# A change to a kernel

A Trainium2 kernel in Tile. Each change is traced through the code before it is run; then its result is given, and at the end why.

## The inputs

From the reference program:

~~~python
kernel_name = 'mk_flamingo_gated_d2_seqx_r4_493b93'
~~~

The reference program's inputs, by name, type and shape:

~~~text
x: float32 [4, 512, 512]
ctx_2048: float32 [4, 512, 512]
g_xattn: float32 [2]
g_ffn: float32 [2]
L0_xattn_wq: float32 [512, 512]
L0_xattn_bq: float32 [512]
L0_xattn_wkv: float32 [1024, 512]
L0_xattn_bkv: float32 [1024]
L0_xattn_wp: float32 [512, 512]
L0_xattn_bp: float32 [512]
L0_ffn_gate_w: float32 [512, 8]
L0_ffn_w1: float32 [8, 512, 448]
L0_ffn_w2: float32 [8, 448, 512]
L0_ffn_w3: float32 [8, 512, 448]
L0_ffn_sw1: float32 [512, 448]
L0_ffn_sw2: float32 [448, 512]
L0_ffn_sw3: float32 [512, 448]
L0_ffn_expert_bias: float32 [8]
L1_xattn_ln_w: float32 [512]
L1_xattn_ln_b: float32 [512]
L1_xattn_wq: float32 [2048, 512]
L1_xattn_wq_scale: float32 []
L1_xattn_q_in_scale: float32 [512]
L1_xattn_wqx: float32 [2048, 512]
L1_xattn_wqx_scale: float32 []
L1_xattn_qx_in_scale: float32 [512]
L1_xattn_wk: float32 [1024, 512]
L1_xattn_wk_scale: float32 []
L1_xattn_k_in_scale: float32 [512]
L1_xattn_wv: float32 [1024, 512]
L1_xattn_wv_scale: float32 []
L1_xattn_v_in_scale: float32 [512]
L1_xattn_w_kv_x: float32 [2048, 512]
L1_xattn_qln_w: float32 [128]
L1_xattn_qln_b: float32 [128]
L1_xattn_kln_w: float32 [128]
L1_xattn_kln_b: float32 [128]
L1_xattn_qxln_w: float32 [128]
L1_xattn_qxln_b: float32 [128]
L1_xattn_kxln_w: float32 [128]
L1_xattn_kxln_b: float32 [128]
L1_xattn_wproj: float32 [512, 4096]
L1_xattn_proj_w_scale: float32 []
L1_xattn_proj_in_scale: float32 []
L1_xattn_proj_smooth: float32 [4096]
L1_ffn_w_gate_up: float32 [2816, 512]
L1_ffn_w_down: float32 [512, 1408]
L1_ffn_norm_weight: float32 [512]
~~~

## The kernel

This version passes the check below. Parts that the changes do not touch are left out, as marked.

~~~python
import math
from contextlib import ExitStack
from functools import partial
import concourse.bass as bass
import concourse.tile as tile
from concourse import mybir
from concourse.bass import ts
from concourse.masks import make_identity
from concourse._compat import with_exitstack
F32 = mybir.dt.float32
BF = mybir.dt.bfloat16
F32R = mybir.dt.float32r
# ... lines 13 to 16 left out
AX = mybir.AxisListType
PSUM = bass.MemoryType.PSUM
P = 128
B, S, D = 4, 512, 512
T = B * S
NT = T // P
TB = S // P
KC = D // P
EPS = 1e-5
# ... lines 26 to 28 left out
E, HID, HC = 8, 448, 112
NHC = HID // HC
SLOTS = (2 * T + E * (P - 1)) // P
G, HPG, D1 = 8, 2, 128
FP8_MAX = 448.0
NP = G // 2
HP = 2 * HPG
F, FCH = 1408, 352
NF = F // P
_COLS = [
# ... lines 39 to 43 left out
_ROWS = [
# ... lines 45 to 48 left out
    out, at = {}, 0
# ... lines 50 to 53 left out
COLS, NCOLS = _offsets(_COLS)
ROWS, NROWS = _offsets(_ROWS)
class Kernel:
    def __init__(self, ctx, tc, a, out):
        self.tc, self.nc, self.a, self.out = tc, tc.nc, a, out
        self.flip = 0
        nc = self.nc
        const = ctx.enter_context(tc.tile_pool(name="const", bufs=1))
        self.const = const
        self.small = ctx.enter_context(tc.tile_pool(name="small", bufs=4))
        self.x = const.tile([P, NT, D], F32, name="x_res")
        xv = a["x"].rearrange("(n p) d -> p n d", p=P)
        self.pcol = const.tile([P, NCOLS], F32, name="pcol_sb")
        self.rows = const.tile([P, NROWS], F32, name="rows_sb")
        nc.sync.dma_start(self.pcol, a["pcol"])
        nc.sync.dma_start(self.rows, a["rows"].partition_broadcast(P))
        for b in range(B):
            nc.sync.dma_start(self.x[:, ts(b, TB), :], xv[:, ts(b, TB), :])
        self.ident = const.tile([P, P], F32, name="ident")
        make_identity(nc, self.ident)
        self.identb = const.tile([P, P], BF, name="identb")
        nc.vector.tensor_copy(self.identb, self.ident)
        self.ones = const.tile([P, P], F32, name="ones")
        nc.gpsimd.memset(self.ones, 1.0)
        self.neghalf = const.tile([P, 8], F32, name="neghalf")
        nc.gpsimd.memset(self.neghalf, -0.5)
        self.tg = const.tile([P, 4], F32, name="tg")
        nc.scalar.activation(self.tg, self.row("gates"), AF.Tanh)
    def col(self, name):
        lo, hi = COLS[name]
        return self.pcol[:, lo:hi]
    def row(self, name):
        lo, hi = ROWS[name]
        return self.rows[:, lo:hi]
# ... lines 88 to 102 left out
    def layernorm(self, pairs):
        nc, n = self.nc, len(pairs)
        mv = self.small.tile([P, n, 2], F32, tag="ln_mv")
        for i, (_, src) in enumerate(pairs):
            st = self.small.tile([P, 6], F32, tag="ln_st")
            nc.vector.bn_stats(st, src)
            nc.vector.bn_aggr(mv[:, i, :], st)
        rstd = self.small.tile([P, n], F32, tag="ln_rstd")
        self.rsqrt_eps(rstd, mv[:, :, 1], n)
        for i, (dst, src) in enumerate(pairs):
            nc.vector.tensor_scalar(
                dst, src, mv[:, i, 0:1], rstd[:, i : i + 1], ALU.subtract, ALU.mult
            )
    def int8_scales(self, s, r, amax):
        nc = self.nc
        nc.vector.tensor_scalar(s, amax, 1.0 / 127.0, 1e-8, ALU.mult, ALU.max)
        nc.vector.reciprocal(r, s)
    def absmax(self, out, src):
        self.nc.vector.tensor_reduce(out, src, AX.X, ALU.max, apply_absolute_value=True)
    def round_codes(self, out, src, r, tmp):
        nc = self.nc
        nc.vector.tensor_scalar(tmp, src, r, MAGIC, ALU.mult, ALU.add)
        nc.vector.tensor_scalar(out, tmp, -MAGIC, None, ALU.add)
    def round_e4m3(self, out, y, e, c, t):
        nc = self.nc
        nc.vector.tensor_scalar(e, y.bitcast(U16), 0x7F80, None, ALU.bitwise_and)
# ... lines 129 to 139 stand in the diff
    def later(self, ticks, step):
        self.due.setdefault(self.now + ticks, []).append(step)
    def fill(self, steps, every):
        self.steps, self.every = list(steps), every
    def tick(self):
        for step in self.due.pop(self.now, []):
            step()
        if self.steps and self.now % self.every == 0:
            self.steps.pop(0)()
        self.now += 1
    def fill_all(self):
        while self.steps:
            self.steps.pop(0)()
# ... lines 153 to 155 left out
def xattn_int8(k):
    nc, tc, a = k.nc, k.tc, k.a
    HG = KC
    with ExitStack() as ctx:
        wpool = ctx.enter_context(tc.tile_pool(name="a_w", bufs=1))
        p1 = ctx.enter_context(tc.tile_pool(name="a_1", bufs=1))
        p2 = ctx.enter_context(tc.tile_pool(name="a_2", bufs=2))
        p4 = ctx.enter_context(tc.tile_pool(name="a_4", bufs=4))
        p5 = ctx.enter_context(tc.tile_pool(name="a_5", bufs=5))
        p6 = ctx.enter_context(tc.tile_pool(name="a_6", bufs=6))
        dram = ctx.enter_context(
            tc.tile_pool(name="a_d", bufs=2, space=bass.MemoryType.DRAM)
        )
        ps_m = ctx.enter_context(tc.tile_pool(name="a_psm", bufs=2, space=PSUM))
        ps_s = ctx.enter_context(tc.tile_pool(name="a_pss", bufs=2, space=PSUM))
        ps_t = ctx.enter_context(tc.tile_pool(name="a_pst", bufs=2, space=PSUM))
        ps_o = ctx.enter_context(tc.tile_pool(name="a_pso", bufs=2, space=PSUM))
        scale = 1.0 / math.sqrt(DH0)
# ... lines 174 to 186 left out
        k.slots = tc.dram_tile([SLOTS * P, D], F32, name="slots_in")
# ... lines 188 to 191 left out
        def coded_weight(name):
            am = k.small.tile([P, KC], F32, tag="w_am")
            ws = []
# ... lines 195 to 202 left out
            codes = p1.tile([P, KC, D], BF, tag="a_xc", name=f"codes_{name}")
# ... lines 204 to 207 left out
                pt = ps_m.tile([P, D], BF, tag="ps_m", name=f"ptw_{name}{ic}")
# ... lines 209 to 212 left out
        wqT, sq = coded_weight("wq")
# ... lines 214 to 217 left out
        pb = ps_m.tile([P, D], F32, tag="ps_m", name="sp_rows")
# ... lines 219 to 237 left out
        def prepare(b):
            ctxT = ctxTs.pop(b)
# ... lines 240 to 244 left out
            def codes():
                xns = [
                    p6.tile([P, D], F32, tag="a_tmp", name=f"a_xn{b}_{t}") for t in range(TB)
                ]
                k.layernorm([(xn, k.x[:, b * TB + t, :]) for t, xn in enumerate(xns)])
                am = k.small.tile([P, TB], F32, tag="x_am")
                for t, xn in enumerate(xns):
                    k.absmax(am[:, t : t + 1], xn)
                rx = k.small.tile([P, TB], F32, tag="x_r")
                k.int8_scales(sx, rx, am)
                for t, xn in enumerate(xns):
                    k.round_codes(xc[:, t, :], xn, rx[:, t : t + 1], xn)
            def value(t):
                pv = ps_m.tile([P, D], F32, tag="ps_m")
# ... lines 259 to 265 left out
                pt = ps_m.tile([P, S], BF, tag="ps_m")
# ... lines 267 to 270 left out
                pb = ps_m.tile([P, S], F32, tag="ps_m")
# ... lines 272 to 282 left out
                pk = ps_m.tile([P, S], F32, tag="ps_m")
# ... lines 284 to 292 left out
                pq = ps_m.tile([P, S], F32, tag="ps_m")
# ... lines 294 to 304 left out
        def attend(line, b, oc, qk, of, batch):
# ... lines 306 to 326 left out
            def turn(h, qt):
                half = qt // 2
                if qt % 2 == 0:
                    got["pT", h, half] = p6.tile(
# ... lines 331 to 337 left out
            def weigh(half):
                pTs = [got.pop(("pT", h, half)) for h in range(4)]
                po = ps_o.tile([P, 2 * P], F32, tag="ps_o")
# ... lines 341 to 347 left out
            def codes(qt):
                pt = ps_m.tile([P, D], F32, tag="ps_m")
                for c in range(KC):
                    nc.tensor.transpose(pt[:, ts(c, P)], batch["oT", c][:, ts(qt, P)], k.ident)
                rs = k.small.tile([P, H0], F32, tag="a_rs")
                nc.vector.reciprocal(rs, sums[:, qt, :])
                o = p6.tile([P, D], F32, tag="a_tmp")
                nc.vector.tensor_tensor(
                    o.rearrange("p (h d) -> p h d", d=DH0),
                    pt.rearrange("p (h d) -> p h d", d=DH0),
                    rs[:, :, None].to_broadcast([P, H0, DH0]),
                    ALU.mult,
                )
                am = k.small.tile([P, 1], F32, tag="o_am")
                k.absmax(am, o)
                so = k.small.tile([P, 1], F32, tag="o_s")
                ro = k.small.tile([P, 1], F32, tag="o_r")
                k.int8_scales(so, ro, am)
                c8 = p2.tile([P, D], BF, tag="a_oc")
                k.round_codes(c8, o, ro, o)
                got["c8", qt] = c8, so
            def project(qt):
                c8, so = got.pop(("c8", qt))
                pt = ps_m.tile([P, D], BF, tag="ps_m")
# ... lines 372 to 375 left out
                pp = ps_m.tile([P, D], F32, tag="ps_m")
# ... lines 377 to 397 left out
        line = Line()
        of, steps = prepare(0)
        qk, more = heads(0, 0, of)
        for step in steps + more:
            step()
        for b in range(B):
            batch = {}
            for oc in range(HG):
                now, now_of = qk, of
                if oc + 1 < HG:
                    qk, steps = heads(b, oc + 1, of)
                elif b + 1 < B:
                    load_ctx(b + 1)
                    of, steps = prepare(b + 1)
                    qk, more = heads(b + 1, 0, of)
                    steps = steps + more
                else:
                    steps = []
                line.fill(steps, 1)
# ... lines 417 to 429 stand in the diff
        ps_o = ctx.enter_context(tc.tile_pool(name="m_pso", bufs=2, space=PSUM))
        rows_in = k.slots
        rows_out = tc.dram_tile([SLOTS * P, D], F32, name="slots_out")
        w13 = [p1.tile([P, KC, 2, HID], F32, name=f"m_w13_{j}") for j in range(2)]
        w2 = [p1.tile([HC, NHC, D], F32, name=f"m_w2_{j}") for j in range(2)]
        def load_shared():
            nc.sync.dma_start(w13[1], a["sw13"])
            nc.sync.dma_start(w2[1], a["sw2"])
        gw = p1.tile([P, KC, E], F32, name="gate_w")
        nc.sync.dma_start(gw, a["gate_w"].rearrange("(c p) e -> p c e", p=P))
        load_shared()
# ... lines 441 to 448 left out
        iota_s = iota([1, SLOTS], "iota_s", [[1, SLOTS]])
        before = p1.tile([P, P], F32, name="before")
        nc.gpsimd.affine_select(
            before, k.ones, pattern=[[1, P]], compare_op=ALU.is_gt, fill=0.0, base=0,
            channel_multiplier=-1,
        )
        csum = [p1.tile([P, 8 + NT, E], F32, name=f"csum{j}") for j in range(2)]
        esum = [p1.tile([P, 4 + E], F32, name=f"esum{j}") for j in range(2)]
        for j in range(2):
            nc.gpsimd.memset(csum[j], 0.0)
            nc.gpsimd.memset(esum[j], 0.0)
# ... lines 460 to 470 stand in the diff
                pt = ps_m.tile([P, S], F32, tag="ps_m")
                for t in range(TB):
                    nc.tensor.transpose(pt[:, ts(t, P)], xn[b][:, t, ts(c, P)], k.ident)
                k.evac(xT[b][:, c, :], pt)
            pg = ps_m.tile([P, TB, E], F32, tag="ps_m")
            for t in range(TB):
                for c in range(KC):
                    nc.tensor.matmul(
                        pg[:, t, :], lhsT=xT[b][:, c, ts(t, P)], rhs=gw[:, c, :],
                        start=(c == 0), stop=(c == KC - 1),
# ... lines 481 to 487 stand in the diff
                for half, pp in enumerate((pu, pw)):
                    for c in range(KC):
                        nc.tensor.matmul(
                            pp, lhsT=w13[1][:, c, half, ts(m, HC)], rhs=xT[b][:, c, :],
                            start=(c == 0), stop=(c == KC - 1),
                        )
                sl = p4.tile([P, S], F32, tag="m_row", name=f"m_sl{b}_{m}")
                nc.scalar.activation(sl[:HC], pu, AF.Silu)
                nc.vector.tensor_tensor(h[:, m, :], sl[:HC], pw, ALU.mult)
            for t in range(TB):
                po = ps_o.tile([P, D], F32, tag="ps_o")
                for m in range(NHC):
                    nc.tensor.matmul(
                        po, lhsT=h[:, m, ts(t, P)], rhs=w2[1][:, m, :],
                        start=(m == 0), stop=(m == NHC - 1),
# ... lines 503 to 510 stand in the diff
            return p1.tile([P, NT, E], F32, name=name)
        def by_token(name):
            return p1.tile([P, NT], F32, name=name)
        mx = by_token("r_mx")
        nc.vector.tensor_reduce(mx, lg, AX.X, ALU.max)
        sc = by_expert("r_sc")
        nc.vector.tensor_tensor(sc, lg, bc(mx), ALU.subtract)
        nc.scalar.activation(sc, sc, AF.Exp)
        sm = by_token("r_sm")
        nc.vector.tensor_reduce(sm, sc, AX.X, ALU.add)
        nc.vector.reciprocal(sm, sm)
        nc.vector.tensor_tensor(sc, sc, bc(sm), ALU.mult)
        sel = by_expert("r_sel")
        nc.vector.tensor_tensor(
            sel, sc, k.row("e_bias")[:, None, :].to_broadcast([P, NT, E]), ALU.add
        )
        iota_b = iota8[:, None, :].to_broadcast([P, NT, E])
        hots = []
        for r in range(2):
# ... lines 530 to 534 left out
            first = by_token(f"r_first{r}")
# ... lines 536 to 543 left out
        pt = ps_m.tile([P, 2, NT, E], F32, tag="ps_m", name="r_counts")
# ... lines 545 to 547 left out
        src = 0
# ... lines 549 to 562 left out
        src = 0
# ... lines 564 to 582 left out
        for r, hot in enumerate(hots):
# ... lines 584 to 586 left out
            nc.vector.tensor_reduce(pos, at, AX.X, ALU.add)
            posi = p1.tile([P, NT], I32, name=f"r_posi{r}")
            nc.vector.tensor_copy(posi, pos)
            where.append(posi)
            nc.vector.tensor_tensor(at, hot, sc, ALU.mult)
            s = by_token(f"r_s{r}")
            nc.vector.tensor_reduce(s, at, AX.X, ALU.add)
            score.append(s)
        def at_rows(of, r, n):
            return bass.IndirectOffsetOnAxis(ap=where[r][:, n : n + 1], axis=0)
        scatters = []
        for n in range(NT):
            for r in range(2):
                row = p4.tile([P, D], F32, tag="m_row", name=f"m_row{n}_{r}")
                nc.vector.tensor_scalar(
                    row, xn[n // TB][:, n % TB, :], score[r][:, n : n + 1], None, ALU.mult
                )
                scatters.append(
                    nc.gpsimd.indirect_dma_start(rows_in, at_rows(where, r, n), row, None).ins
# ... lines 606 to 611 stand in the diff
                owners[:, s : s + 1], engines=(mybir.EngineType.SP,), min_val=0, max_val=E - 1,
                skip_runtime_bounds_check_because="it is at most E - 1 by construction",
# ... lines 614 to 621 stand in the diff
                    mybir.DependencyInfo(mybir.DependencyClass.Sync, mybir.DependencyReason.DATA),
                    reason="any of them may write a row of the slot",
                )
            got["work", s] = work
        def load_down(s):
            nc.sync.dma_start(w2[s % 2], a["w2"][got["e", s]], cond=got["new", s])
        def turn_in(s):
            work = got["work", s]
            pt = ps_m.tile([P, KC, P], F32, tag="ps_m")
            for c in range(KC):
                nc.tensor.transpose(pt[:, c, :], work[:, 0, ts(c, P)], k.ident)
            k.evac(work[:, 1, :].rearrange("p (c t) -> p c t", c=KC), pt)
        def up(s):
            work, w = got["work", s], w13[s % 2]
            pu = ps_h.tile([P, HID], F32, tag="ps_h")
            pw = ps_h.tile([P, HID], F32, tag="ps_h")
            for c in range(KC):
                for half, pp in enumerate((pu, pw)):
                    nc.tensor.matmul(
                        pp, lhsT=work[:, 1, ts(c, P)], rhs=w[:, c, half, :],
                        start=(c == 0), stop=(c == KC - 1),
                    )
            nc.scalar.activation(work[:, 2, 0:HID], pu, AF.Silu)
            nc.vector.tensor_tensor(work[:, 2, 0:HID], work[:, 2, 0:HID], pw, ALU.mult)
        def turn_hidden(s):
            work = got["work", s]
            pt = ps_m.tile([P, NHC, P], F32, tag="ps_m")
            for m in range(NHC):
                nc.tensor.transpose(pt[:HC, m, :], work[:, 2, ts(m, HC)], k.ident)
            k.evac(work[:HC, 3, :].rearrange("p (c t) -> p c t", c=NHC), pt[:HC])
        def down(s):
            work, w = got.pop(("work", s)), w2[s % 2]
            po = ps_o.tile([P, D], F32, tag="ps_o")
            for m in range(NHC):
                nc.tensor.matmul(
                    po, lhsT=work[:HC, 3, ts(m, P)], rhs=w[:, m, :],
                    start=(m == 0), stop=(m == NHC - 1),
# ... lines 659 to 665 stand in the diff
        turn_in(0)
        up(0)
        turn_in(1)
        for s in range(SLOTS):
            if s + 1 < SLOTS:
                up(s + 1)
            turn_hidden(s)
            if s + 2 < SLOTS:
                load(s + 2)
                turn_in(s + 2)
# ... lines 676 to 711 stand in the diff
        nc.gpsimd.tensor_tensor(hl[:, 1, :], raw, hl[:, 0, :].bitcast(F32), ALU.subtract)
        nc.sync.dma_start(to, hl.bitcast(F32))
    def fetch(pool, of):
        raw = pool.tile([P, 512], F32, tag="s_raw")
        nc.sync.dma_start(raw, of)
        return raw
# ... lines 718 to 745 stand in the diff
        p2 = ctx.enter_context(tc.tile_pool(name="g_2", bufs=2))
        p3 = ctx.enter_context(tc.tile_pool(name="g_3", bufs=3))
        p4 = ctx.enter_context(tc.tile_pool(name="g_4", bufs=4))
        p5 = ctx.enter_context(tc.tile_pool(name="g_5", bufs=5))
        p6 = ctx.enter_context(tc.tile_pool(name="g_6", bufs=6))
        ps_p = ctx.enter_context(tc.tile_pool(name="g_psp", bufs=2, space=PSUM))
        ps_s = ctx.enter_context(tc.tile_pool(name="g_pss", bufs=2, space=PSUM))
# ... lines 753 to 763 stand in the diff
            ws2[name] = p1.tile([P, 1], F32, name=f"{name}2")
            nc.vector.tensor_tensor(ws2[name], ws[name], ws[name], ALU.mult)
            nc.vector.tensor_scalar(ws2[name], ws2[name], 1.0 / D1, None, ALU.mult)
# ... lines 767 to 801 stand in the diff
                w = p6.tile([P, 2, 512], F32R, tag="g_w", name=f"g_w{source}{tag}_{c}")
                nc.sync.dma_start(w.bitcast(F32), scratch[source][i, :, c])
                made.append(w)
# ... lines 805 to 822 stand in the diff
            kT = p2.tile([P, 2, S], F32, tag="g_kT", name=f"g_kT{tag}")
            v = p2.tile([P, TB, 2 * D1], F32, tag="g_v", name=f"g_v{tag}")
            got = {}
            def multiply_q(t):
                if t == 0:
                    got["q"] = load_w("qx" if src else "q", i, tag)
                pq = ps_p.tile([P, HP, D1], F32, tag="ps_p")
                for c in range(KC):
                    for half in range(2):
                        nc.tensor.matmul(
                            pq, lhsT=sources[1 if src else 0][:, c, ts(t, P)],
                            rhs=got["q"][c][:, half, :],
                            start=(c == 0 and half == 0), stop=(c == KC - 1 and half == 1),
                        )
                hn = p5.tile([P, HP, D1], F32, tag="g_tmp")
                normalised(pq, HP, "wqx_s" if src else "wq_s", hn)
                got["hq", t] = hn
            def turn_q(t):
                hn = got.pop(("hq", t))
                pt = ps_t.tile([P, HP, P], F32, tag="ps_t")
                for h in range(HP):
                    nc.tensor.transpose(pt[:, h, :], hn[:, h, :], k.ident)
                n = "qxln" if src else "qln"
                nc.scalar.activation(
                    qT[:, :, ts(t, P)], pt, AF.Identity,
                    scale=k.col(f"{n}_w"), bias=k.col(f"{n}_b"),
# ... lines 849 to 898 stand in the diff
            got, codes = {}, []
            wp = []
            for h in range(HP):
                w = p4.tile([P, 2, 512], F32R, tag="g_wp", name=f"g_wp{b}_{i}_{src}_{h}")
                nc.sync.dma_start(w.bitcast(F32), scratch["proj"][i, src, h])
                wp.append(w)
            def scores(n, h, qt):
                pss = ps_s.tile([P, S], F32, tag="ps_s")
                nc.tensor.matmul(
                    pss, lhsT=qT[:, h, ts(qt, P)], rhs=kT[:, h // HPG, :], start=True, stop=True
                )
                nm = k.small.tile([P, 1], F32, tag="nm")
                nc.vector.tensor_reduce(nm, pss, AX.X, ALU.max, negate=True)
                p = p3.tile([P, S], F32, tag="g_p")
                sm = k.small.tile([P, 1], F32, tag="g_sm")
                nc.scalar.activation(p, pss, AF.Exp, bias=nm, accum_out=sm)
                rs = k.small.tile([P, 1], F32, tag="g_rs")
                nc.vector.reciprocal(rs, sm)
                nc.gpsimd.tensor_scalar(p, p, rs, 1.0, ALU.mult, ALU.mult)
                got[n] = p
            def turn(n, h, qt):
                if qt == 0:
                    got["pT"] = p3.tile([P, TB, S], F32, tag="g_pT", name=f"g_pT{b}_{i}_{src}_{h}")
                p = got.pop(n)
                pt = ps_t.tile([P, TB, P], F32, tag="ps_t")
                for c in range(TB):
                    nc.tensor.transpose(pt[:, c, :], p[:, ts(c, P)], k.ident)
                k.evac(got["pT"][:, :, ts(qt, P)], pt)
                if qt == TB - 1:
                    got["full", h] = got.pop("pT")
            def weigh(h):
                pT = got.pop(("full", h))
                po = ps_o.tile([P, S], F32, tag="ps_o")
                for c in range(TB):
                    nc.tensor.matmul(
                        po, lhsT=v[:, c, ts(h // HPG, D1)], rhs=pT[:, c, :],
                        start=(c == 0), stop=(c == TB - 1),
# ... lines 936 to 942 stand in the diff
                for h, cq in enumerate(codes):
                    for half in range(2):
                        nc.tensor.matmul(
                            po, lhsT=cq[:, ts(t, P)], rhs=wp[h][:, half, :],
                            start=(h == 0 and half == 0), stop=(h == HP - 1 and half == 1),
                        )
                xt = k.x[:, b * TB + t, :]
                nc.vector.scalar_tensor_tensor(xt, po, gain, xt, ALU.mult, ALU.add)
            units = [(h, qt) for h in range(HP) for qt in range(TB)]
            for n, (h, qt) in enumerate(units):
                line.later(2, partial(turn, n, h, qt))
                if qt == TB - 1:
                    line.later(3, partial(weigh, h))
                if n == len(units) - 1:
                    for t in range(TB):
                        line.later(6 + t, partial(project_out, t))
# ... lines 959 to 967 stand in the diff
            now, steps = qkv, []
            if n + 1 < len(units):
                nb, ni, nsrc = units[n + 1]
                if nb != b:
                    sources, steps = tokens(nb)
                qkv, more = project_in(nb, ni, nsrc, sources)
                steps = steps + more
            line.fill(steps, 1)
# ... lines 976 to 989 stand in the diff
    out = k.out.rearrange("(n p) d -> p n d", p=P)
    with ExitStack() as ctx:
        p1 = ctx.enter_context(tc.tile_pool(name="f_1", bufs=1))
        p2 = ctx.enter_context(tc.tile_pool(name="f_2", bufs=2))
        ps_t = ctx.enter_context(tc.tile_pool(name="f_pst", bufs=2, space=PSUM))
        ps_g = ctx.enter_context(tc.tile_pool(name="f_psg", bufs=4, space=PSUM))
        ps_o = ctx.enter_context(tc.tile_pool(name="f_pso", bufs=2, space=PSUM))
        norm_w = k.spread(p1, "norm_w")
        def ternary(name, n, cols):
            codes = p1.tile([P, n, cols], BF, name=f"codes_{name}")
            inv = p1.tile([P, 1], F32, name=f"inv_{name}")
            part = p1.tile([P, n], F32, name=f"part_{name}")
            raws = []
            for i in range(n):
                w = p1.tile([P, cols], F32, tag=f"raw_{name}{i}", name=f"raw_{name}{i}")
                nc.sync.dma_start(w, a[name][:, i, :])
                nc.vector.tensor_reduce(
                    part[:, i : i + 1], w, AX.X, ALU.add, apply_absolute_value=True
                )
                raws.append(w)
# ... lines 1010 to 1041 left out
        def enter(n):
            xt = k.x[:, n, :]
            xn = p2.tile([P, D], F32, tag="t_xn")
# ... lines 1045 to 1060 left out
        def widen(xcT, dq):
            hid = p2.tile([P, F], F32, tag="t_hid")
            for j in range(F // FCH):
                pg = ps_g.tile([P, FCH], F32, tag="ps_g")
                pu = ps_g.tile([P, FCH], F32, tag="ps_g")
                for ps, c0 in ((pg, j * FCH), (pu, F + j * FCH)):
                    for c in range(KC):
                        nc.tensor.matmul(
                            ps, lhsT=xcT[:, ts(c, P)], rhs=wg[:, c, c0 : c0 + FCH],
# ... lines 1070 to 1080 left out
        def leave(n, hc, dq2):
# ... lines 1082 to 1088 left out
            po = ps_o.tile([P, D], F32, tag="ps_o")
            for f in range(NF):
                nc.tensor.matmul(
                    po, lhsT=hcT[:, f, :], rhs=wd[:, f, :],
                    start=(f == 0), stop=(f == NF - 1),
                )
            y = p2.tile([P, D], F32, tag="t_y")
            nc.vector.scalar_tensor_tensor(y, po, dq2, xt, ALU.mult, ALU.add)
            nc.sync.dma_start(out[:, n, :], y)
        coded, hidden = enter(0), None
        for n in range(NT):
            now, before = coded, hidden
            if n + 1 < NT:
                coded = enter(n + 1)
            hidden = widen(*now)
            if before is not None:
                leave(n - 1, *before)
        leave(NT - 1, *hidden)
@with_exitstack
def kernel_body(ctx: ExitStack, tc: tile.TileContext, a: dict, out: bass.AP):
# ... lines 1109 to 1116 stand in the diff
    i = {name: np.asarray(v) for name, v in inputs.items()}
    x1, xf = "L1_xattn_", "L1_ffn_"
    def cols(v, n):
        return v.reshape(n, P).T
    where = {
        "bq": (i["L0_xattn_bq"], 4), "bk": (i["L0_xattn_bkv"][:D], 4),
        "ln_w": (i[x1 + "ln_w"], 4), "ln_b": (i[x1 + "ln_b"], 4),
        "q_in": (i[x1 + "q_in_scale"], 4), "qx_in": (i[x1 + "qx_in_scale"], 4),
        "k_in": (i[x1 + "k_in_scale"], 4), "v_in": (i[x1 + "v_in_scale"], 4),
        "smooth": (i[x1 + "proj_smooth"], 32),
    }
    for h in ("q", "qx", "k", "kx"):
        for s in ("w", "b"):
            where[f"{h}ln_{s}"] = (i[f"{x1}{h}ln_{s}"], 1)
    pcol = np.concatenate([cols(*where[name]) for name, _ in _COLS], axis=1)
    row = {
        "e_bias": i["L0_ffn_expert_bias"],
        "gates": np.concatenate([i["g_xattn"], i["g_ffn"]]),
        "wq_s": i[x1 + "wq_scale"], "wqx_s": i[x1 + "wqx_scale"], "wk_s": i[x1 + "wk_scale"],
        "wv_s": i[x1 + "wv_scale"], "pw_s": i[x1 + "proj_w_scale"],
        "pin_s": i[x1 + "proj_in_scale"],
    }
    rows = np.concatenate([row[name].reshape(-1) for name, _ in _ROWS])
# ... lines 1140 to 1147 left out
    w_kvx = np.concatenate([lin(wkvx[: G * D1]), lin(wkvx[G * D1 :])], axis=3)
# ... lines 1149 to 1182 left out
~~~

## The check

Each version is built for the chip and then run in the instruction-level simulator with its race detector on. The run must end, and the outputs must be finite and agree with the reference within bounds. A version can fail by a data race, a semaphore race, a deadlock, NaN or inf, wrong values, a read of memory that it has not written, or a refusal by the build. The simulator fills memory that was never written with NaN and refuses most reads of bytes that still belong to an earlier tile. Tile gives a tile its slot at its first write; tiles of one tag take their slots in the order in which the code first writes them, while other ready work may be reordered; a deadlock over slots is found when the kernel is built.

## Change 1, to the kernel above

~~~diff
--- before.py
+++ after.py
@@ -129,11 +129,56 @@
         nc.vector.tensor_scalar(c, e.bitcast(BF), 2.0**-6, 1.5 * 2.0**20, ALU.max, ALU.mult)
         nc.gpsimd.tensor_tensor(t, y, c, ALU.add)
         nc.gpsimd.tensor_tensor(out, t, c, ALU.subtract)
+    def normalised(self, hn, ps, heads, sq, ws=None, ws2=None):
+        nc = self.nc
+        nc.scalar.activation(sq, ps, AF.Square)
+        ss = self.small.tile([P, heads], F32, tag="g_ss")
+        nc.vector.tensor_reduce(ss, sq, AX.X, ALU.add)
+        nc.vector.tensor_scalar(ss, ss, ws2 or 1.0 / D1, EPS, ALU.mult, ALU.add)
+        rstd = self.small.tile([P, heads], F32, tag="g_rstd")
+        nc.gpsimd.tensor_tensor(rstd, ss, self.neghalf[:, :heads], ALU.pow)
+        if ws is not None:
+            nc.vector.tensor_scalar(rstd, rstd, ws, None, ALU.mult)
+        nc.vector.tensor_tensor(
+            hn, ps, rstd[:, :, None].to_broadcast([P, heads, D1]), ALU.mult
+        )
     def row_of(self, ps, vec):
         nc = self.nc
         diag = self.small.tile([P, P], F32, tag="diag")
         nc.gpsimd.tensor_scalar(diag, self.ident, vec, 1.0, ALU.mult, ALU.mult)
         nc.tensor.matmul(ps, lhsT=self.ones, rhs=diag, start=True, stop=True)
+class Codes:
+    def __init__(self, k, pool):
+        nc = k.nc
+        self.k, self.pool = k, pool
+        lo, hi = COLS["q_in"][0], COLS["smooth"][1]
+        self.rin = pool.tile([P, hi - lo], F32, name="r_in")
+        nc.vector.reciprocal(self.rin, k.pcol[:, lo:hi])
+    def place(self, i, dtype, name):
+        return self.pool.tile([P, KC, S], dtype, tag=f"g_xq{i}", name=name)
+    def tokens(self, b, new_xn, new_tmp, new_ps, pool):
+        k, nc = self.k, self.k.nc
+        xq = [self.place(i, F32R, f"g_xq{i}_{b}") for i in range(4)]
+        got = {}
+        def norm():
+            xn = new_xn(b)
+            k.layernorm([(xn[:, t, :], k.x[:, b * TB + t, :]) for t in range(TB)])
+            k.layernorm([(xn[:, t, :], xn[:, t, :]) for t in range(TB)])
+            got["xn"] = xn
+        def codes(c):
+            xn = got["xn"]
+            pt = new_ps()
+            for t in range(TB):
+                nc.tensor.transpose(pt[:, ts(t, P)], xn[:, t, ts(c, P)], k.ident)
+            lnT = new_tmp()
+            nc.vector.tensor_scalar(
+                lnT, pt, k.col("ln_w")[:, c : c + 1], k.col("ln_b")[:, c : c + 1],
+                ALU.mult, ALU.add,
+            )
+            for i in range(4):
+                j = i * KC + c
+                fp8_codes(k, pool, new_tmp(), xq[i][:, c, :], lnT, self.rin[:, j : j + 1])
+        return xq, [norm] + [partial(codes, c) for c in range(KC)]
 class Line:
     def __init__(self):
         self.now, self.due, self.steps, self.every = 0, {}, [], 1
@@ -417,13 +462,13 @@
                 attend(line, b, oc, now, now_of, batch)
                 line.fill_all()
         line.drain()
-def moe(k, split):
+def moe(k, split, codes8, scratch):
     nc, tc, a = k.nc, k.tc, k.a
     with ExitStack() as ctx:
         p1 = ctx.enter_context(tc.tile_pool(name="m_1", bufs=1))
         p2 = ctx.enter_context(tc.tile_pool(name="m_2", bufs=2))
         p4 = ctx.enter_context(tc.tile_pool(name="m_4", bufs=4))
-        p7 = ctx.enter_context(tc.tile_pool(name="m_7", bufs=7))
+        p6 = ctx.enter_context(tc.tile_pool(name="m_6", bufs=6))
         ps = ctx.enter_context(tc.tile_pool(name="m_s", bufs=2))
         ps_m = ctx.enter_context(tc.tile_pool(name="m_psm", bufs=2, space=PSUM))
         ps_h = ctx.enter_context(tc.tile_pool(name="m_psh", bufs=4, space=PSUM))
@@ -460,11 +505,8 @@
         xT, xn = [], []
         lg = p1.tile([P, NT, E], F32, name="logits")
         for b in range(B):
-            xn.append(p7.tile([P, TB, D], F32, tag="m_big", name=f"m_xn{b}"))
-            if b < 2:
-                xT.append(p7.tile([P, KC, S], F32, tag="m_big", name=f"m_xT{b}"))
-            else:
-                xT.append(p1.tile([P, KC, S], F32, name=f"m_xT{b}"))
+            xn.append(p6.tile([P, TB, D], F32, tag="m_big", name=f"m_xn{b}"))
+            xT.append(codes8.place(b, F32, f"m_xT{b}"))
         for b in range(B):
             k.layernorm([(xn[b][:, t, :], k.x[:, b * TB + t, :]) for t in range(TB)])
             for c in range(KC):
@@ -481,7 +523,7 @@
                     )
             k.evac(lg[:, ts(b, TB), :], pg)
         def shared(b):
-            h = p7.tile([HC, NHC, S], F32, tag="m_big", name=f"m_h{b}")
+            h = p6.tile([HC, NHC, S], F32, tag="m_big", name=f"m_h{b}")
             for m in range(NHC):
                 pu = ps_h.tile([HC, S], F32, tag="ps_h")
                 pw = ps_h.tile([HC, S], F32, tag="ps_h")
@@ -503,8 +545,6 @@
                     )
                 xt = k.x[:, b * TB + t, :]
                 nc.vector.scalar_tensor_tensor(xt, po, k.tg[:, 2:3], xt, ALU.mult, ALU.add)
-        shared(0)
-        shared(1)
         def bc(col):
             return col[:, :, None].to_broadcast([P, NT, E])
         def by_expert(name):
@@ -606,6 +646,8 @@
                 )
                 tc.declare_no_dep(scatters[-1], group="scatter", reason="rows are distinct")
                 tc.add_to_no_dep_group("scatter", scatters[-1])
+        for b in range(B):
+            shared(b)
         got = {}
         def load(s):
             e = got["e", s] = nc.values_load(
@@ -614,8 +656,9 @@
             )
             got["new", s] = None if s < 2 else e != got["e", s - 2]
             nc.sync.dma_start(w13[s % 2], a["w13"][e], cond=got["new", s])
-            work = p7.tile([P, 4, D], F32, tag="m_big", name=f"m_work{s}")
-            rows = nc.sync.dma_start(work[:, 0, :], rows_in[ts(s, P), :])
+        def load_rows(s):
+            work = p6.tile([P, 4, D], F32, tag="m_big", name=f"m_work{s}")
+            rows = nc.scalar.dma_start(work[:, 0, :], rows_in[ts(s, P), :])
             for scatter in scatters:
                 tc.add_manual_dep(
                     rows.ins, scatter.name,
@@ -659,7 +702,9 @@
                 )
             y = p4.tile([P, D], F32, tag="m_row", name=f"m_y{s}")
             nc.scalar.activation(y, po, AF.Copy, scale=k.tg[:, 2:3])
-            nc.sync.dma_start(rows_out[ts(s, P), :], y)
+            nc.scalar.dma_start(rows_out[ts(s, P), :], y)
+        for s in range(4):
+            load_rows(s)
         for s in range(2):
             load(s)
             load_down(s)
@@ -676,36 +721,93 @@
             down(s)
             if s + 2 < SLOTS:
                 load_down(s + 2)
+            if s + 4 < SLOTS:
+                load_rows(s + 4)
             for _ in range(-(-len(split) // (SLOTS - s))):
                 split.pop(0)(ps)
-        load_shared()
-        shared(2)
-        shared(3)
-        for n in range(NT):
+        ctxT = []
+        for b in range(B):
+            ctxT.append(p6.tile([P, KC, S], F32, tag="m_big", name=f"m_ctxT{b}"))
+            nc.sync.dma_start(
+                ctxT[b], a["ctxT"][:, ts(b, S)].rearrange("(c p) t -> p c t", p=P)
+            )
+        kaff = p1.tile([P, 2], F32, name="kx_affine")
+        for j, name in enumerate(("kxln_w", "kxln_b")):
+            nc.vector.tensor_scalar(
+                kaff[:, j : j + 1], k.col(name), 1.0 / math.sqrt(D1), None, ALU.mult
+            )
+        def fetch(n):
             for r in range(2):
                 y = p4.tile([P, D], F32, tag="m_row", name=f"m_got{n}_{r}")
                 nc.gpsimd.indirect_dma_start(y, None, rows_out, at_rows(where, r, n))
                 xt = k.x[:, n, :]
                 nc.vector.tensor_tensor(xt, xt, y, ALU.add)
+        def context(i):
+            w = p6.tile([P, KC, 512], F32, tag="m_big", name=f"m_wx{i}")
+            nc.sync.dma_start(w, a["w_kvx"][i])
+            for c in range(KC):
+                centred(k, w[:, c, 0:256], 2)
+            for b in range(B):
+                kv = p6.tile([P, 2, 2 * S], F32, tag="m_big", name=f"m_kv{i}_{b}")
+                kT = kv[:, 0, :].rearrange("p (h s) -> p h s", h=2)
+                v = kv[:, 1, :].rearrange("p (t d) -> p t d", t=TB)
+                for t in range(TB):
+                    pk = ps_h.tile([P, 2 * 2, D1], F32, tag="ps_h")
+                    for c in range(KC):
+                        nc.tensor.matmul(
+                            pk, lhsT=ctxT[b][:, c, ts(t, P)], rhs=w[:, c, :],
+                            start=(c == 0), stop=(c == KC - 1),
+                        )
+                    hn = p4.tile([P, 2, 2, D1], F32, tag="m_row", name=f"m_hn{i}_{b}_{t}")
+                    k.normalised(hn[:, 0], pk[:, 0:2, :], 2, hn[:, 1])
+                    nc.scalar.copy(v[:, t, :].rearrange("p (h d) -> p h d", d=D1), pk[:, 2:4, :])
+                    pt = ps_m.tile([P, 2, P], F32, tag="ps_m")
+                    for h in range(2):
+                        nc.tensor.transpose(pt[:, h, :], hn[:, 0, h, :], k.ident)
+                    nc.vector.tensor_scalar(
+                        kT[:, :, ts(t, P)], pt, kaff[:, 0:1], kaff[:, 1:2], ALU.mult, ALU.add
+                    )
+                nc.sync.dma_start(scratch["kx"][b, i], kv)
+                yield
+        def new_xn(b):
+            return p6.tile([P, TB, D], F32, tag="m_big", name=f"g_xn{b}")
+        def new_tmp():
+            return p4.tile([P, S], F32, tag="m_row", name="m_tmp")
+        def new_ps():
+            return ps_m.tile([P, S], F32, tag="ps_m", name="m_ps")
+        for n in range(TB):
+            fetch(n)
+        first, steps = codes8.tokens(0, new_xn, new_tmp, new_ps, p2)
+        rest = list(range(TB, NT))
+        n = 0
+        for i in range(NP):
+            for _ in context(i):
+                n += 1
+                if n >= 3 and steps:
+                    steps.pop(0)()
+                elif rest:
+                    for _ in range(2):
+                        if rest:
+                            fetch(rest.pop(0))
+        return first
+def centred(k, w, heads):
+    nc = k.nc
+    wv = w.rearrange("p (h d) -> p h d", d=D1)
+    m = k.small.tile([P, heads], F32, tag="s_mean")
+    nc.vector.tensor_reduce(m, wv, AX.X, ALU.add)
+    nc.vector.tensor_scalar(m, m, -1.0 / D1, None, ALU.mult)
+    nc.vector.tensor_tensor(wv, wv, m[:, :, None].to_broadcast([P, heads, D1]), ALU.add)
 def split_weights(k):
     nc, tc, a = k.nc, k.tc, k.a
     s = {
         "q": tc.dram_tile([NP, P, KC, 2, 512], F32, name="s_q"),
         "qx": tc.dram_tile([NP, P, KC, 2, 512], F32, name="s_qx"),
         "kv": tc.dram_tile([NP, P, KC, 2, 512], F32, name="s_kv"),
-        "kvx": tc.dram_tile([NP, P, KC, 512], F32, name="s_kvx"),
+        "kx": tc.dram_tile([B, NP, P, 2, 2 * S], F32, name="s_kx"),
         "proj": tc.dram_tile([NP, 2, HP, P, 2, 512], F32, name="s_proj"),
     }
     def scaled(out, raw, name, c):
         nc.vector.tensor_scalar(out, raw, k.col(name)[:, c : c + 1], None, ALU.mult)
-    def centred(pool, w, heads):
-        wv = w.rearrange("p (h d) -> p h d", d=D1)
-        m = k.small.tile([P, heads], F32, tag="s_mean")
-        nc.vector.tensor_reduce(m, wv, AX.X, ALU.add)
-        nc.vector.tensor_scalar(m, m, -1.0 / D1, None, ALU.mult)
-        nc.vector.tensor_tensor(
-            wv, wv, m[:, :, None].to_broadcast([P, heads, D1]), ALU.add
-        )
     def halves(pool, raw, to):
         hl = pool.tile([P, 2, 512], F32R, tag="s_hl")
         nc.scalar.copy(hl[:, 0, :], raw)
@@ -718,28 +820,24 @@
     def query(name, i, c, pool):
         raw = fetch(pool, a[f"w_{name}"][i, :, c, :])
         scaled(raw, raw, f"{name}_in", c)
-        centred(pool, raw, HP)
+        centred(k, raw, HP)
         halves(pool, raw, s[name][i, :, c])
     def key_value(i, c, pool):
         raw = fetch(pool, a["w_kv"][i, :, c, :])
         scaled(raw[:, 0:256], raw[:, 0:256], "k_in", c)
         scaled(raw[:, 256:512], raw[:, 256:512], "v_in", c)
-        centred(pool, raw[:, 0:256], 2)
+        centred(k, raw[:, 0:256], 2)
         halves(pool, raw, s["kv"][i, :, c])
-    def key_value_x(i, c, pool):
-        raw = fetch(pool, a["w_kvx"][i, :, c, :])
-        centred(pool, raw[:, 0:256], 2)
-        nc.sync.dma_start(s["kvx"][i, :, c], raw)
     def project(i, src, h, pool):
         halves(pool, fetch(pool, a["w_proj"][i, src, h]), s["proj"][i, src, h])
     steps = []
     for i in range(NP):
         for name in ("q", "qx"):
             steps += [partial(query, name, i, c) for c in range(KC)]
-        steps += [partial(f, i, c) for f in (key_value, key_value_x) for c in range(KC)]
+        steps += [partial(key_value, i, c) for c in range(KC)]
         steps += [partial(project, i, src, h) for src in range(2) for h in range(HP)]
     return s, steps
-def xattn_fp8(k, scratch):
+def xattn_fp8(k, scratch, codes8, sources):
     nc, tc, a = k.nc, k.tc, k.a
     with ExitStack() as ctx:
         p1 = ctx.enter_context(tc.tile_pool(name="g_1", bufs=1))
@@ -753,11 +851,7 @@
         ps_t = ctx.enter_context(tc.tile_pool(name="g_pst", bufs=2, space=PSUM))
         ps_o = ctx.enter_context(tc.tile_pool(name="g_pso", bufs=2, space=PSUM))
         scale = 1.0 / math.sqrt(D1)
-        lo, hi = COLS["q_in"][0], COLS["smooth"][1]
-        rin = p1.tile([P, hi - lo], F32, name="r_in")
-        nc.vector.reciprocal(rin, k.pcol[:, lo:hi])
-        one = p1.tile([P, 1], F32, name="g_one")
-        nc.vector.memset(one, 1.0)
+        rin = codes8.rin
         ws, ws2 = {}, {}
         for name in ("wq_s", "wqx_s", "wk_s"):
             ws[name] = k.row(name)
@@ -767,35 +861,17 @@
         gain = p1.tile([P, 1], F32, name="out_gain")
         nc.vector.tensor_tensor(gain, k.row("pin_s"), k.row("pw_s"), ALU.mult)
         nc.vector.tensor_tensor(gain, gain, k.tg[:, 1:2], ALU.mult)
-        kaff = p1.tile([P, 4], F32, name="k_affine")
-        for i, name in enumerate(("kln_w", "kln_b", "kxln_w", "kxln_b")):
+        kaff = p1.tile([P, 2], F32, name="k_affine")
+        for i, name in enumerate(("kln_w", "kln_b")):
             nc.vector.tensor_scalar(kaff[:, i : i + 1], k.col(name), scale, None, ALU.mult)
+        def new_xn(b):
+            return p3.tile([P, TB, D], F32, tag="g_pT", name=f"g_xn{b}")
+        def new_tmp():
+            return p5.tile([P, S], F32, tag="g_tmp", name="g_tmp")
+        def new_ps():
+            return ps_p.tile([P, S], F32, tag="ps_p", name="g_ps")
         def tokens(b):
-            ctxT = p1.tile([P, KC, S], F32, tag="g_ctxT", name=f"g_ctxT{b}")
-            nc.sync.dma_start(ctxT, a["ctxT"][:, ts(b, S)].rearrange("(c p) t -> p c t", p=P))
-            xq = [
-                p1.tile([P, KC, S], F32R, tag=f"g_xq{i}", name=f"g_xq{i}_{b}") for i in range(4)
-            ]
-            got = {}
-            def norm():
-                xn = p3.tile([P, TB, D], F32, tag="g_pT", name=f"g_xn{b}")
-                k.layernorm([(xn[:, t, :], k.x[:, b * TB + t, :]) for t in range(TB)])
-                k.layernorm([(xn[:, t, :], xn[:, t, :]) for t in range(TB)])
-                got["xn"] = xn
-            def codes(c):
-                xn = got["xn"]
-                pt = ps_p.tile([P, S], F32, tag="ps_p")
-                for t in range(TB):
-                    nc.tensor.transpose(pt[:, ts(t, P)], xn[:, t, ts(c, P)], k.ident)
-                lnT = p5.tile([P, S], F32, tag="g_tmp")
-                nc.vector.tensor_scalar(
-                    lnT, pt, k.col("ln_w")[:, c : c + 1], k.col("ln_b")[:, c : c + 1],
-                    ALU.mult, ALU.add,
-                )
-                for i in range(4):
-                    j = i * KC + c
-                    fp8_codes(k, p2, p5, xq[i][:, c, :], lnT, rin[:, j : j + 1])
-            return (*xq, ctxT), [norm] + [partial(codes, c) for c in range(KC)]
+            return codes8.tokens(b, new_xn, new_tmp, new_ps, p2)
         def load_w(source, i, tag):
             made = []
             for c in range(KC):
@@ -805,18 +881,7 @@
             return made
         def normalised(ps, heads, w_scale, hn):
             sq = p5.tile([P, heads, D1], F32, tag="g_tmp")
-            nc.scalar.activation(sq, ps, AF.Square)
-            ss = k.small.tile([P, heads], F32, tag="g_ss")
-            nc.vector.tensor_reduce(ss, sq, AX.X, ALU.add)
-            mul = ws2[w_scale] if w_scale else 1.0 / D1
-            nc.vector.tensor_scalar(ss, ss, mul, EPS, ALU.mult, ALU.add)
-            rstd = k.small.tile([P, heads], F32, tag="g_rstd")
-            nc.gpsimd.tensor_tensor(rstd, ss, k.neghalf[:, :heads], ALU.pow)
-            if w_scale:
-                nc.vector.tensor_scalar(rstd, rstd, ws[w_scale], None, ALU.mult)
-            nc.vector.tensor_tensor(
-                hn, ps, rstd[:, :, None].to_broadcast([P, heads, D1]), ALU.mult
-            )
+            k.normalised(hn, ps, heads, sq, ws[w_scale], ws2[w_scale])
         def project_in(b, i, src, sources):
             tag = f"{b}_{i}_{src}"
             qT = p2.tile([P, HP, S], F32, tag="g_qT", name=f"g_qT{tag}")
@@ -849,50 +914,36 @@
                 )
             def multiply_kv(t):
                 pk = ps_p.tile([P, 2 * 2, D1], F32, tag="ps_p")
-                if src:
-                    if t == 0:
-                        got["kv"] = []
-                        for half in range(2):
-                            w = p6.tile([P, 2, 512], F32, tag="g_w", name=f"g_wx{tag}_{half}")
-                            nc.sync.dma_start(w, scratch["kvx"][i, :, ts(half, 2)])
-                            got["kv"] += [w[:, 0, :], w[:, 1, :]]
+                if t == 0:
+                    got["kv"] = load_w("kv", i, tag)
+                for half, of in ((0, 2), (1, 3)):
                     for c in range(KC):
-                        nc.tensor.matmul(
-                            pk, lhsT=sources[4][:, c, ts(t, P)], rhs=got["kv"][c],
-                            start=(c == 0), stop=(c == KC - 1),
-                        )
-                else:
-                    if t == 0:
-                        got["kv"] = load_w("kv", i, tag)
-                    for half, of in ((0, 2), (1, 3)):
-                        for c in range(KC):
-                            for part in range(2):
-                                nc.tensor.matmul(
-                                    pk[:, ts(half, 2), :], lhsT=sources[of][:, c, ts(t, P)],
-                                    rhs=got["kv"][c][:, part, ts(half, 256)],
-                                    start=(c == 0 and part == 0),
-                                    stop=(c == KC - 1 and part == 1),
-                                )
+                        for part in range(2):
+                            nc.tensor.matmul(
+                                pk[:, ts(half, 2), :], lhsT=sources[of][:, c, ts(t, P)],
+                                rhs=got["kv"][c][:, part, ts(half, 256)],
+                                start=(c == 0 and part == 0),
+                                stop=(c == KC - 1 and part == 1),
+                            )
                 hn = p5.tile([P, 2, D1], F32, tag="g_tmp")
-                normalised(pk[:, 0:2, :], 2, None if src else "wk_s", hn)
+                normalised(pk[:, 0:2, :], 2, "wk_s", hn)
                 got["hk", t] = hn
                 vt = v[:, t, :].rearrange("p (h d) -> p h d", d=D1)
-                if src:
-                    nc.scalar.copy(vt, pk[:, 2:4, :])
-                else:
-                    nc.scalar.activation(vt, pk[:, 2:4, :], AF.Copy, scale=k.row("wv_s"))
+                nc.scalar.activation(vt, pk[:, 2:4, :], AF.Copy, scale=k.row("wv_s"))
             def turn_k(t):
                 hn = got.pop(("hk", t))
                 pt = ps_t.tile([P, 2, P], F32, tag="ps_t")
                 for h in range(2):
                     nc.tensor.transpose(pt[:, h, :], hn[:, h, :], k.ident)
-                j = 2 if src else 0
                 nc.vector.tensor_scalar(
-                    kT[:, :, ts(t, P)], pt, kaff[:, j : j + 1], kaff[:, j + 1 : j + 2],
-                    ALU.mult, ALU.add,
+                    kT[:, :, ts(t, P)], pt, kaff[:, 0:1], kaff[:, 1:2], ALU.mult, ALU.add
                 )
             steps = [partial(f, t) for t in range(TB) for f in (multiply_q, turn_q)]
-            steps += [partial(f, t) for t in range(TB) for f in (multiply_kv, turn_k)]
+            if src:
+                nc.sync.dma_start(kT.rearrange("p h s -> p (h s)"), scratch["kx"][b, i, :, 0])
+                nc.sync.dma_start(v.rearrange("p t d -> p (t d)"), scratch["kx"][b, i, :, 1])
+            else:
+                steps += [partial(f, t) for t in range(TB) for f in (multiply_kv, turn_k)]
             return (qT, kT, v), steps
         def attend(line, b, i, src, qkv):
             qT, kT, v = qkv
@@ -936,7 +987,7 @@
                     )
                 cq = p5.tile([P, S], F32R, tag="g_cq", name=f"g_cq{b}_{i}_{src}{h}")
                 j = 4 * KC + src * G * HPG + i * HP + h
-                fp8_codes(k, p2, p5, cq, po, rin[:, j : j + 1])
+                fp8_codes(k, p2, new_tmp(), cq, po, rin[:, j : j + 1])
                 codes.append(cq)
             def project_out(t):
                 po = ps_o.tile([P, D], F32, tag="ps_o")
@@ -959,9 +1010,8 @@
                 scores(n, h, qt)
                 line.tick()
         line = Line()
-        sources, steps = tokens(0)
-        qkv, more = project_in(0, 0, 0, sources)
-        for step in steps + more:
+        qkv, steps = project_in(0, 0, 0, sources)
+        for step in steps:
             step()
         units = [(b, i, src) for b in range(B) for i in range(NP) for src in range(2)]
         for n, (b, i, src) in enumerate(units):
@@ -976,14 +1026,13 @@
             attend(line, b, i, src, now)
             line.fill_all()
         line.drain()
-def fp8_codes(k, pool, pool_t, out, src, r):
+def fp8_codes(k, pool, t, out, src, r):
     nc = k.nc
     y = pool.tile([P, S], BF, tag="f_y")
     nc.vector.tensor_scalar(y, src, r, FP8_MAX, ALU.mult, ALU.min)
     nc.vector.tensor_scalar(y, y, -FP8_MAX, None, ALU.max)
     e = pool.tile([P, S], U16, tag="f_e")
     c = pool.tile([P, S], BF, tag="f_c")
-    t = pool_t.tile([P, S], F32, tag="g_tmp")
     k.round_e4m3(out, y, e, c, t)
 def ffn_ternary(k):
     nc, tc, a = k.nc, k.tc, k.a
@@ -1109,8 +1158,10 @@
     k = Kernel(ctx, tc, a, out)
     xattn_int8(k)
     scratch, split = split_weights(k)
-    moe(k, split)
-    xattn_fp8(k, scratch)
+    with tc.tile_pool(name="codes", bufs=1) as pool:
+        codes8 = Codes(k, pool)
+        first = moe(k, split, codes8, scratch)
+        xattn_fp8(k, scratch, codes8, first)
     ffn_ternary(k)
 def _arrays(inputs):
     import numpy as np
~~~

### Trace

1. Hunks, in order.
 - `Kernel.normalised` and class `Codes`: a shared norm helper, the reciprocals `rin`, tags `g_xq0`..`g_xq3`, and a token coder with caller-supplied tiles.
 - `moe` signature and pool: `m_7` with 7 slots becomes `m_6` with 6, tag `m_big`.
 - `xn` stays in `m_big`; `xT[b]` moves to `codes8.place(b, F32, ...)`.
 - `shared(b)`: `h` from `p6`; the calls move after the scatters, all four there.
 - `load` is split: `load_rows` on the scalar queue, four ahead; `y` is stored from the scalar queue.
 - Tail: `ctxT` x4, `context(i)`, `w`, `kv` and `g_xn0`, all in `m_big`; `m_hn` and `m_tmp` in `m_row`; `pk` in `ps_h`; `pt` and `m_ps` in `ps_m`.
 - `split_weights`: `kvx` scratch goes, `kx` `[B, NP, P, 2, 2*S]` comes.
 - `xattn_fp8`: `sources` is passed in; the src=1 keys and values are loaded from `kx`; `fp8_codes` takes `t`.
 - `kernel_body`: a `codes` pool around both phases.

2. `Codes.place`. Does `xT[b]` share bytes with a live `xq[i]`? Both have tag `g_xq{i}`, bufs=1, 4*512*4 = 8192 bytes. Order per tag: `xT[b]`, then `xq` of batch 0. `xT[b]` is last read in `shared(b)`; `xq` is first written in `codes(0)`, much later in code. The wait runs forward only, so this closes.

3. Space. Large items per partition: `x` 32 KiB, `w13` 28, `w2` 16, `m_big` 48, `m_row` 8, the split pool 12, `g_xq` 32, `f_y`/`f_e`/`f_c` in two buffers 6. That is 182 KiB, with small tiles of roughly ten more in `m_1` alone, besides those of `small` and `const`, against about 208 KiB usable in the Trainium skill's SBUF page. The margin exceeds 5 KiB, although the left-out tiles prevent an exact total.

4. First part of `m_big`, 6 slots. `xn0`..`xn3` take four, `h0` and `h1` the other two. `h2` needs a release: `xn0` is last read by the `row` multiplies, which stand before `for b in range(B): shared(b)`. Those need only `m_row` slots, released by the scatters. `h2`, `h3` proceed, then `work0`..`work3`. No cycle here.

5. Expert loop. `load_rows(s + 4)` comes after `down(s)`, the last reader of `work{s}`. At most five are wanted, in six slots. SLOTS = (4096 + 1016) // 128 = 39; the last `load_rows` is 38 at s = 34. `turn_in(s + 2)` reads `got["work", s+2]`, set two trips earlier. The manual Sync dependencies on the scatters remain on `rows.ins`. Closed.

6. Shared weights. Expert loads overwrite `w13[1]` in `load(1)`, now after all four `shared` calls in code, and tracked on the tile. `load_shared()` at the start still supplies them, so removal of the second call is sound.

7. Tail, who holds `m_big`? `ctxT[0..3]` take 4 slots and are read by `lhsT=ctxT[b][:, c, ts(t, P)]` for every i, so `ctxT[0]` stays until i = 3. `w` of i takes a fifth, read through b = 3 of that i. `kv{i}_{b}` takes the sixth and is released by `nc.sync.dma_start(scratch["kx"][b, i], kv)`.
 Trips n = 1 and n = 2: 4 + 1 + 1 = 6. `kv0_1` waits for the store of `kv0_0`, which depends on nothing later. These progress.

8. Where does the seventh tile enter? `if n >= 3 and steps: steps.pop(0)()`. After the third yield (i=0, b=2), `norm` writes `xn = new_xn(b)`, an `m_big` tile. It takes the slot that `kv0_2` leaves. Held: `ctxT0..3`, `w0`, `g_xn0` = 6. The readers of `g_xn0` are `codes(0)`..`codes(3)`, issued at n = 4, 5, 6, 7, so its release needs n = 7, after `kv0_3`, `w1`, `kv1_0`, `kv1_1`, `kv1_2` in code order.

9. Does `kv0_3` get stuck at once? Its candidate slots are `w0` or `g_xn0`. `w0` is read last by the matmuls of b=3, t=3. `ps_h` has 4 slots, so `pk` for t = 0..3 can all be multiplied without any `kv` write, provided ready matmuls pass the blocked `nc.scalar.copy(v[...], ...)`. Then `w0` is released and `kv0_3` can take its slot. So this trip need not stop; a jam here is possible but not forced.

10. The next trip. `kv0_3` is stored, and `w1` (next in tag order) takes its slot. `codes(0)` runs at n = 4. Held again: `ctxT0..3`, `g_xn0`, `w1` = 6. `kv1_0` is next in `m_big`. Which of the six can be released without it?
 - `ctxT`: read by contexts 1, 2 and 3, for all b including b = 0 of i = 3. Those need many later `pk` tiles.
 - `w1`: read by 16 `pk` groups (b = 0..3, t = 0..3). `ps_h` holds 4. `pk` is released only after `nc.scalar.copy(v[:, t, :]..., pk[:, 2:4, :])`, a write into `kv1_0`. The fifth group never gets a bank, so `w1` stays held.
 - `g_xn0`: needs `codes(1)`, `codes(2)`, `codes(3)`, the first of which follows `kv1_0` in code.

11. Can `codes(1)` be pulled ahead of the blocked `kv1_0`? It starts with `pt = new_ps()`, tag `ps_m`, 2 slots. In tag order the four `pt` tiles of i=1, b=0 come first. `pt` of t=0 and t=1 can be transposed, but each is released only by `nc.vector.tensor_scalar(kT[:, :, ts(t, P)], pt, ...)`, a write into `kv1_0`. So `pt` of t=2 never gets its slot, and `m_ps` of `codes(1)` stands behind it. Reordering cannot pass one tag's first-write order. The cycle is `kv1_0` -> slot of `g_xn0` -> `codes(1)` -> `ps_m` slot -> `kT` write -> `kv1_0`.

12. Is step 10's count right about bufs? `tc.tile_pool(name="m_6", bufs=6)`, and every one of these tiles names `tag="m_big"`. The older `work` and `h` tiles are already released. Six holders, none releasable: no schedule avoids it.

13. Remaining places, briefly. `kv` to `kx`: `kv[:, 0, :]` holds kT flattened as (h s) and `kv[:, 1, :]` as (t d), matching the two loads in `project_in`. `fp8_codes` takes its `t` tile from the caller; the order `t` after `lnT` stays within 4 `m_row` slots. The `rest` fetches: 12 entries; n = 1 and 2 take four, and eight remain after the steps run out at n = 7, with n = 8..16 enough for them. The GpSimd `pow` uses SBUF operands only. `pk` of shape `[P, 4, 128]` fits one 2 KiB bank.

14. Weighing. Layout, dependencies and space show no fault. The certain fault is `m_big`: six slots for four `ctxT`, one `w`, a long-lived `g_xn0` and a `kv`, with `ps_h` and `ps_m` too shallow to bypass it. The forecast is a slot deadlock, found at the build, at the latest at `kv1_0`.

Verdict before the run: it deadlocks (chance of passing: 4 in 100).

### Result

The version deadlocked.

~~~text
DeadlockException: Deadlock detected!
Tile m_kv1_0_9184 (needed by I-9198, InstTensorCopy from kernel.py::763) is waiting for a slot of tag 'm_big' of pool 'm_6' (bufs=6); all of that tag's slots are held by g_xn0_9002, m_ctxT0_8667, m_ctxT1_8669, m_ctxT2_8671, m_ctxT3_8673, m_wx1_9166.
Tile pt_9235 (needed by I-9236, InstMatmult from kernel.py::766) is waiting for a slot of tag 'ps_m' of pool 'm_psm' (bufs=2); all of that tag's slots are held by pt_9199, pt_9217.
Tile pk_9306 (needed by I-9307, InstMatmult from kernel.py::757) is waiting for a slot of tag 'ps_h' of pool 'm_psh' (bufs=4); all of that tag's slots are held by pk_9185, pk_9203, pk_9221, pk_9239.
If the tiles on a line above must be live at the same time, raise bufs= for their tag or give some of them another tag.
  line 1230, in kernel: with tile.TileContext(nc) as tc:
~~~

## Trying a fix

Steps 8, 10 and 11 found it: `m_kv1_0` lacks a slot of `m_big` (bufs=6), held by `g_xn0`, four `m_ctxT` and `m_wx1`; `pt` and `pk` lack theirs of `ps_m` and `ps_h`. The repair gives `g_xn0` bytes in `w13[1]`, idle after the experts.

~~~diff
--- before.py
+++ after.py
@@ -771,5 +771,6 @@
                 yield
         def new_xn(b):
-            return p6.tile([P, TB, D], F32, tag="m_big", name=f"g_xn{b}")
+            flat = w13[1].rearrange("p c h d -> p (c h d)")
+            return flat[:, 0 : TB * D].rearrange("p (t d) -> p t d", t=TB)
         def new_tmp():
             return p4.tile([P, S], F32, tag="m_row", name="m_tmp")
~~~

At every point of the tail in code order, `m_big` now needs at most four `ctxT`, one `w` and one `kv`: six slots. `w13[1]` has 4 * 2 * 448 = 3584 elements per partition and the view needs 2048, so no space is added. Its last expert matmuls stand earlier and are tracked. The remaining risks are the view over a conditionally loaded tile, and a fault in `xattn_fp8`, where `v` is loaded before the last `weigh` of an older unit; `g_wp` already has that order. Chance of passing: 82 in 100.

The patched version passed the check.

The run confirms that the view in `w13[1]` closes the fault and that the load of `v` before an older `weigh` is no obstacle; the patched version was not run on a chip. The patch cures the fault and keeps the whole change. It adds one wait, of `norm` on the last expert's use of `w13[1]`, which precedes the fetches that `norm` needs anyway. No other printed place needs the same mend.

## Why change 1 failed

The rule that decides it comes from the check's description: tiles of one tag are first written in code order, so a blocked tile also blocks those of its tag that follow. Before the change `g_xn` took slots of `g_pT` in `xattn_fp8`, while the projected keys and values had tags of their own, `g_kT` and `g_v`. So `g_xn` could not hold a slot that the keys and values needed.

On a chip. The build stops while the instructions are being ordered, so no program exists and nothing reaches a chip.

On a chip. The build stops while the instructions are being ordered, so no program exists and nothing reaches a chip.

The trace in hindsight. The forecast was right. Steps 10 and 11 decided it, and both hold.

The result settles the doubt of step 9: `m_wx1` obtained a slot, so `m_kv0_3` got through and the jam came at `m_kv1_0`. Step 3 rested on left-out tiles for its "roughly ten more"; the patched version was built with the same pools, so the space suffices, though its total stays unprinted. Step 13 lists no second fault, and the patched version, which keeps the layout of `kx`, passed.

To carry over. When a change interleaves a second stage's steps into a loop and both draw on one tag, count the tiles live at each first write against `bufs`. Then check whether the PSUM tags shared by both stages let the stage that would release a slot run ahead of the blocked write.
